# A change to a kernel

A Trainium2 kernel in raw Bass. Each change is traced through the code before it is run; then its result is given, and at the end why.

## The inputs

The reference program's inputs, by name, type and shape:

~~~text
x: float32 [12500, 16]
src: int32 [412500]
dst: int32 [412500]
edge_attr_16: float32 [412500, 16]
edge_attr_8: float32 [412500, 8]
node_vec1: float32 [12500, 1]
L0_gnn_W1: float32 [16, 256]
L0_gnn_b1: float32 [256]
L0_gnn_W2: float32 [256, 256]
L0_gnn_b2: float32 [256]
L0_gnn_root: float32 [16, 16]
L0_gnn_bias: float32 [16]
L0_gnn_gamma: float32 [16]
L0_gnn_beta: float32 [16]
L1_gnn_W_msg_tp: float32 [16, 8, 16]
L1_gnn_W_msg_lin: float32 [16, 16]
L1_gnn_W_upd_tp: float32 [16, 16, 16]
L1_gnn_W_upd_lin: float32 [16, 16]
~~~

## The kernel

This version passes the check below. Parts that the changes do not touch are left out, as marked.

~~~python
import math
from contextlib import ExitStack, contextmanager
import numpy as np
import concourse.bass as bass
from concourse import mybir
P = 128
D = 16
T = 8
GE = P * T
W = 2
WIDE = 4
ACT_TILES = 3
RING = 4
AHEAD = 3
TP = T - WIDE
TABLES = TP + 1
HR = P // D
HI = 2 * HR
# ... lines 19 to 21 left out
i32, i16 = mybir.dt.int32, mybir.dt.int16
ALU = mybir.AluOpType
ACT = mybir.ActivationFunctionType
X = mybir.AxisListType.X
def need(engine, sem, count):
    if isinstance(count, int) and count <= 0:
        return
    engine.wait_ge(sem, count)
def each(engine, count, body, head=2, tail=0):
    for c in range(head):
        body(c, c % 2, c // 2)
    assert (count - head - tail) % 2 == 0
    with engine.Fori(0, (count - head - tail) // 2) as i:
        for u in range(head, head + 2):
            body(i * 2 + u, u % 2, i + u // 2)
    for c in range(count - tail, count):
        body(c, c % 2, c // 2)
def each_ring(engine, count, body, ring=4, laps=1):
    for c in range(laps * ring):
        body(c, c % ring, c // ring)
    assert count % ring == 0
    with engine.Fori(0, count // ring - laps - 1) as i:
        for u in range(ring):
            body(i * ring + (laps * ring + u), u, i + laps)
    for u in range(ring):
        c = count - ring + u
        body(c, u, c // ring)
# ... lines 49 to 62 left out
        def sem(name):
            held.append(c.enter_context(nc.semaphore(name)))
            return held[-1]
        yield sem
        clear_all(nc, held)
class Shapes:
    def __init__(self, n, e):
        self.N, self.E = n, e
        self.FULL = e // GE
        self.G = 2 * math.ceil((self.FULL + 1) / 2)
        self.DUP = GE - e % GE
        assert self.FULL in (self.G - 1, self.G - 2) and self.G % 4 == 0
        self.chunks = [(g0, min(P, self.G - g0)) for g0 in range(0, self.G, P)]
        assert self.chunks[-1][0] < self.FULL
        self.B = math.ceil(n / P)
        self.REST = n - P * (self.B - 1)
        self.NC = math.ceil((self.B + W) / T)
        self.BP = T * self.NC
        self.QB = 4 * math.ceil(n / (4 * P))
# ... lines 82 to 87 stand in the diff
        assert self.FP * self.FC == n and self.FC % 4 == 0
def build(nc, x, src, dst, ea16, ea8, W1, b1, W2, b2, root, bias, gamma, beta,
          Wmsg, Wmsg_lin, Wupd, Wupd_lin, out):
    S = Shapes(x.shape[0], src.shape[0])
    with ExitStack() as ctx:
        def sb(name, shape, dt, c=ctx):
            return c.enter_context(nc.sbuf_tensor(name, shape, dt))
# ... lines 95 to 97 left out
        k.rows = nc.dram_tensor("gather_rows", (S.N, 2 * D), f32, kind="Internal").ap()
        k.dst_rows = nc.dram_tensor("dst_rows", (S.G, GE), i16, kind="Internal").ap()
# ... lines 100 to 105 stand in the diff
        k.ident = sb("ident", [P, P], f32)
        k.identb = sb("identb", [P, P], bf16)
        k.ones = sb("ones", [P, P], f32)
        k.pidx = sb("pidx", [P, 1], f32)
# ... lines 110 to 112 left out
        k.iota = sb("iota", [P, W * P], bf16)
        k.valid = sb("valid", [P, S.BP], f32)
# ... lines 115 to 122 stand in the diff
        k.bd_pre = sb("bd_pre", [P, T, 2 * D], f32)
        k.bd_lin = sb("bd_lin", [P, T, D], f32)
# ... lines 125 to 137 left out
        with semaphores(nc) as sem:
            setup(nc, S, k, sem, src, dst, x, W1, b1, W2, b2, root, bias, gamma, beta)
# ... lines 140 to 142 left out
        k.src_r = sb("src_r", [P, S.G, WIDE], f32)
# ... lines 144 to 159 left out
def setup(nc, S, k, sem, src, dst, x, W1, b1, W2, b2, root, bias, gamma, beta):
    G, chunks = S.G, S.chunks
    CH = len(chunks)
    HALF = S.NC // 2
    with ExitStack() as c:
        def sb(name, shape, dt):
            return c.enter_context(nc.sbuf_tensor(name, shape, dt))
        def ps(name):
            return c.enter_context(nc.psum_tensor(name, [P, 4, P], f32))
# ... lines 169 to 174 stand in the diff
        vals = sb("vals", [P, CH, 4], f32)
        diag = [sb(f"diag{i}", [P, 4, P], f32) for i in range(2)]
        span = sb("span", [P, 2, G], f32)
        smax = sb("smax", [P, 2], f32)
        smax_i = sb("smax_i", [P, 2], i32)
        smax_b = sb("smax_b", [P, 2], i32)
# ... lines 181 to 183 left out
        rows = sb("rows", [P, S.BP, 2 * D], f32)
        ps_d = [ps(f"ps_d{i}") for i in range(2)]
        ps_s = [ps(f"ps_s{i}") for i in range(2)]
        tab_in = [[sem(f"tab_in{w}{i}") for i in range(CH)] for w in "ds"]
        rows_out = sem("rows_out")
# ... lines 189 to 192 left out
        d_perm, s_perm = sem("d_perm"), sem("s_perm")
        diag_ready, spread, vals_out = sem("diag_ready"), sem("spread"), sem("vals_out")
# ... lines 195 to 200 stand in the diff
        block = c.enter_context(nc.Block())
        def real(i):
            g0, n = chunks[i]
            return min(S.FULL, g0 + n) - g0
        def landed(i):
            return 16 * (1 + chunks[i][1] - real(i))
        @block.sync
        def _(sp):
            sp.dma_start(nodes.w1[:, :], W1).then_inc(nodes.w_in, 16)
# ... lines 210 to 215 stand in the diff
                lo, hi = T * c0, min(T * c1, S.B - 1)
# ... lines 217 to 231 stand in the diff
            pool.memset(k.ident[:, :], 0.0).then_inc(cst0, 1)
            pool.memset(k.identb[:, :], 0.0).then_inc(cst0, 1)
            pool.memset(k.ones[:, :], 1.0).then_inc(cst0, 1)
# ... lines 235 to 240 left out
            pool.affine_select(out=k.valid[:, :], in_=k.valid[:, :], compare_op=ALU.is_ge, fill=0.0,
                               base=S.N - 1, pattern=[[-P, S.BP]], channel_multiplier=-1).then_inc(cst, 1)
            pool.iota(iota_i[:, :], pattern=[[1, W * P]], base=0, channel_multiplier=0).then_inc(cst, 1)
            pool.iota(pidx_i[:, :], pattern=[[0, 1]], base=0, channel_multiplier=1).then_inc(cst, 1)
# ... lines 245 to 249 left out
            for i, (g0, n) in enumerate(chunks):
# ... lines 251 to 253 left out
                if i == CH - 1:
                    last = flt[0][i]
# ... lines 256 to 263 left out
        def _(v):
# ... lines 265 to 272 left out
            def least_greatest(i):
                n = chunks[i][1]
                v.wait_ge(tab_in[0][i], landed(i))
                v.tensor_reduce(lohi[0:n, i, 0:1], raw[0][i][:, :], X, ALU.min)
                v.tensor_reduce(lohi[0:n, i, 1:2], raw[0][i][:, :], X, ALU.max).then_inc(reduced, 1)
            def spread_in(i):
                n = chunks[i][1]
                need(v, spread, i - 1)
                v.tensor_tensor(diag[i % 2][0:n, :, 0:n],
                                k.ident[0:n, 0:n].unsqueeze(1).broadcast_to([n, 4, n]),
                                vals[0:n, i, :].unsqueeze(2).broadcast_to([n, 4, n]), ALU.mult
                                ).then_inc(diag_ready, 1)
            def spread_out(i):
                g0, n = chunks[i]
                v.wait_ge(spread, i + 1)
                y = ps_s[i % 2]
# ... lines 289 to 296 stand in the diff
            v.wait_ge(nodes.pre_in, nodes.PRE)
            def body(ch, s, use):
                v.wait_ge(lin.done, ch + 1)
                y = lin.bank(s, 0)[:, :].rearrange("p (b w) -> p b w", w=2 * D)
                v.tensor_copy(rows[:, bass.ds(ch * T, T), D:2 * D], y[:, :, 0:D])
                v.tensor_tensor(k.agg[:, bass.ds(ch * T, T), :], y[:, :, D:2 * D],
                                k.bias[:, :].unsqueeze(1).broadcast_to([P, T, D]), ALU.add
                                ).then_inc(lin.taken, 1)
            each(v, S.NC, body, head=2 + S.NC % 2)
            v.wait_ge(reduced, CH)
# ... lines 307 to 329 left out
        def _(a):
            for i, (g0, n) in enumerate(chunks):
                for w, table in enumerate((dst, src)):
# ... lines 333 to 336 left out
                    for r in range(m, n):
                        a.dma_start(raw[w][i][r:r + 1, :],
                                    table[S.E - GE:S.E].rearrange("(g f) -> g f", f=GE)
                                    ).then_inc(tab_in[w][i], 16)
            def to_float(w, i, done):
                a.wait_ge(tab_in[w][i], landed(i))
                a.activation(flt[w][i][:, :], raw[w][i][:, :], ACT.Copy).then_inc(done, 1)
            def out_of_psum(i, table, banks, turned, taken):
                g0, n = chunks[i]
                a.wait_ge(turned, i + 1)
                for h in range(2):
                    last = a.activation(table[:, g0:g0 + n, 4 * h:4 * h + 4],
                                        banks[h][:, :, 0:n].rearrange("p t g -> p g t"), ACT.Copy)
                last.then_inc(taken, 1)
# ... lines 351 to 359 left out
            norm.scalar(a)
# ... lines 361 to 367 stand in the diff
            for i, (g0, n) in enumerate(chunks):
                pe.wait_ge(s_flt, i + 1)
                need(pe, ev_s, i)
                for t in range(T):
                    last = pe.transpose(ps_s[t // 4][:, t % 4, 0:n], flt[1][i][:, t::T], k.ident[0:n, 0:n])
                last.then_inc(tr_s, 1)
# ... lines 374 to 377 left out
                for t in range(T):
                    last = pe.transpose(ps_d[t // 4][:, t % 4, 0:n], flt[0][i][:, t::T], k.ident[0:n, 0:n])
                last.then_inc(tr_d, 1)
            pe.wait_ge(nodes.pre_in, nodes.PRE)
            pe.wait_ge(h_ready, 1)
            lin.tensor(pe, k.ident[:, :])
            pe.wait_ge(ev_s, CH)
            for i, (g0, n) in enumerate(chunks):
                pe.wait_ge(diag_ready, i + 1)
                need(pe, vals_out, i - 1)
                pe.matmul(ps_s[i % 2][:, :, 0:n], k.ones[0:n, :], diag[i % 2][0:n, :, 0:n],
                          start=True, stop=True).then_inc(spread, 1)
class NodesIn:
    def __init__(self, nc, S, k, sem, c):
        def sb(name, shape, dt):
# ... lines 393 to 403 stand in the diff
    def load_x(self, sp, x):
        S, k = self.S, self.k
# ... lines 406 to 409 left out
    def load_weights(self, sp, b1, W2, b2, root, bias, gamma, beta):
        k, packed, pre_in = self.k, self.packed, self.pre_in
        b2m = b2.rearrange("(i o) -> i o", o=D)
        for b in range(T):
            rows = slice(D * b, D * (b + 1))
# ... lines 415 to 424 stand in the diff
        sp.wait_ge(self.split, 1)
        for r, n in enumerate((0, 1, 2, 0, 1, 0)):
            sp.dma_start(self.k.W1p[D * r:D * (r + 1), :], self.part[n][:, :]).then_inc(self.packed, 16)
    def vector(self, v):
# ... lines 429 to 435 left out
        v.tensor_copy(part[2][:, :], r2[:, :]).then_inc(self.split, 1)
def clear_tables(engine, S, k, zeroed):
    n = S.N * D // 125
    per = [(s, min(512, n - s)) for s in range(0, n, 512)]
    for t in range(TP):
        flat = k.sums[t][0:S.N, :].rearrange("a b -> (a b)").rearrange("(p f) -> p f", p=125)
        for s, m in per:
            engine.dma_start(flat[:, s:s + m], k.zeros[0:125, 0:m]).then_inc(zeroed, 16)
        engine.dma_start(k.sums[t][S.N:, :], k.zeros[:, 0:D]).then_inc(zeroed, 16)
    engine.wait_ge(zeroed, 16 * TP * (len(per) + 1))
class Norm:
    def __init__(self, nc, S, sem, c, name):
        def sb(n, shape):
            return c.enter_context(nc.sbuf_tensor(f"{name}_{n}", shape, f32))
# ... lines 450 to 453 left out
    def vector(self, v, link, x, h):
        def over(t):
# ... lines 456 to 469 left out
class NodeLinear:
    def __init__(self, nc, S, sem, c, name, src, weights, width, last=None):
        self.last = last
        self.S, self.k_src, self.weights, self.width = S, src, weights, width
# ... lines 474 to 482 left out
    def bank(self, s, j):
# ... lines 484 to 522 left out
def layer0(nc, S, k, sem, c, ea16, n_passes):
    G = S.G
    def sb(name, shape, dt):
        return c.enter_context(nc.sbuf_tensor(name, shape, dt))
    def ps(name, shape, dt=f32):
        return c.enter_context(nc.psum_tensor(name, shape, dt))
# ... lines 529 to 532 left out
    hT = [sb(f"hT{s}", [P, 2, 512], f32) for s in range(2)]
    idx = [sb(f"idx{r}", [P, T], i32) for r in range(RING)]
    xg = [sb(f"xg{r}", [P, T, 2 * D], f32) for r in range(RING)]
    prod = [sb(f"prod{s}", [P, 2, D, D], f32) for s in range(2)]
    msg = [sb(f"msg{s}", [P, T, D], f32) for s in range(2)]
    msg_res = sb("msg_res", [P, T, D], f32)
# ... lines 539 to 568 stand in the diff
                def gather(g, r, use):
                    pool.wait_ge(q["idx_ready"], g + 1)
# ... lines 571 to 577 stand in the diff
                        ).then_inc(xg_in[r][t], 16)
                each_ring(pool, G, gather, RING)
# ... lines 580 to 582 left out
            def _(a):
                def indices(g, r):
                    need(a, q["multiplied"], 4 * (g - RING + 1))
                    a.activation(idx[r][:, :], k.src[:, bass.ds(g, 1), :].rearrange("p g t -> p (g t)"),
                                 ACT.Copy).then_inc(q["idx_ready"], 1)
                def edges_hi(g, s, use):
                    a.wait_ge(ea_in[s], 16 * (use + 1))
                    need(a, q["e_turned"], g)
                    a.activation(ea_parts[:, :, 0:3, :],
                                 ea[s][:, :, :].unsqueeze(2).broadcast_to([P, T, 3, D]),
                                 ACT.Copy).then_inc(q["e_hi"], 1)
                def edges_mid(g):
                    a.wait_ge(q["e_res"], g + 1)
                    a.activation(ea_parts[:, :, 3:5, :],
                                 ea_res[:, :, :].unsqueeze(2).broadcast_to([P, T, 2, D]),
                                 ACT.Copy).then_inc(q["e_mid"], 1)
# ... lines 599 to 627 left out
                def body(g, r, lap):
                    ahead = not isinstance(g, int)
                    s = r % 2
                    if ahead or g + 1 < G:
                        relu(g * 2 + 2, 0)
                        relu(g * 2 + 3, 1)
                    if ahead or g + 2 < G:
                        edges_T(g + 2, s)
                    if ahead or g + AHEAD < G:
                        indices(g + AHEAD, (r + AHEAD) % RING)
                    if ahead or g + 3 < G:
                        edges_hi(g + 3, 1 - s, lap * (RING // 2) + (r + 3) // 2)
                    msg_hi(g, s)
# ... lines 641 to 646 stand in the diff
                def turn(g):
                    pe.wait_ge(q["e_lo"], g + 1)
                    need(pe, q["eT_ready"], g)
                    for t in range(T):
                        last = pe.transpose(ps_e[:, t * P:(t + 1) * P],
                                            ea_parts[:, t, :, :].rearrange("p a f -> p (a f)"),
                                            k.identb[:, :])
                    last.then_inc(q["e_turned"], 1)
                def hidden(c, g, half, s):
                    if half == 0:
                        pe.wait_ge(q["eT_ready"], g + 1)
                    for j in range(2):
                        need(pe, q["relued"], 2 * (c - 1) + j + 1)
# ... lines 660 to 676 stand in the diff
                    pe.wait_ge(q["hot_ready"], g + 1)
                    need(pe, q["ps_a_free"], g)
                    for t in range(T):
                        for b in range(W):
                            last = pe.matmul(ps_a[:, b, :, :].rearrange("p a o -> p (a o)"),
                                             hot[s][:, t, b * P:(b + 1) * P],
                                             parts[s][:, t, :, :].rearrange("p a o -> p (a o)"),
# ... lines 684 to 704 stand in the diff
                link = chain(v, q["l0_dve"])
                set_windows(v, link, k, S.B, W, S.B)
                link(v.scalar_tensor_tensor(k.rel[:, :, :],
                                            k.win[:, :].unsqueeze(2).broadcast_to([P, G, T]), float(-P),
                                            k.dst[:, :, :], ALU.mult, ALU.add))
                def edges_res(g, s):
                    v.wait_ge(q["e_hi"], g + 1)
                    need(v, q["e_lo"], g)
                    v.tensor_tensor(ea_res[:, :, :], ea[s][:, :, :], ea_parts[:, :, 0, :],
                                    ALU.subtract).then_inc(q["e_res"], 1)
                    v.wait_ge(q["e_res"], g + 1)
                    v.sem_inc(q["ea_used"], 1)
                def edges_lo(g):
                    v.wait_ge(q["e_mid"], g + 1)
                    v.tensor_tensor(ea_parts[:, :, 5, :], ea_res[:, :, :], ea_parts[:, :, 3, :],
                                    ALU.subtract).then_inc(q["e_lo"], 1)
                def unit(g, r, u, lap):
# ... lines 722 to 728 stand in the diff
                                    ALU.mult).then_inc(q["multiplied"], 1)
                def sum_unit(g, s, u):
                    n = g * 4 + u
                    v.wait_ge(q["multiplied"], n + 1)
                    v.tensor_reduce(msg[s][:, 2 * u:2 * u + 2, :],
                                    prod[u % 2][:, :, :, :], X,
                                    ALU.add).then_inc(q["reduced0"], 1)
                def add_bias(g, s, r):
                    v.wait_ge(q["reduced0"], g * 4 + 4)
                    v.tensor_tensor(msg[s][:, :, :], msg[s][:, :, :], xg[r][:, :, D:2 * D],
                                    ALU.add).then_inc(q["msg_ready"], 1)
                def msg_residue(g, s):
                    v.wait_ge(q["m_hi"], g + 1)
                    need(v, q["m_lo"], g)
                    v.tensor_tensor(msg_res[:, :, :], msg[s][:, :, :], parts[s][:, :, 0, :],
                                    ALU.subtract).then_inc(q["m_res"], 1)
                def msg_lo(g, s):
                    v.wait_ge(q["m_mid"], g + 1)
                    v.tensor_tensor(parts[s][:, :, 2, :], msg_res[:, :, :], parts[s][:, :, 1, :],
                                    ALU.subtract).then_inc(q["m_lo"], 1)
                def one_hot(g, s, tiles):
                    if tiles[0] == 0:
                        need(v, q["scattered"], g - 1)
                    for t in tiles:
                        last = v.tensor_scalar(hot[s][:, t, :], k.iota[:, :],
                                               k.rel[:, bass.ds(g, 1), t:t + 1].rearrange("p g t -> p (g t)"),
# ... lines 755 to 760 stand in the diff
                        link(v.tensor_copy(src_i[:, :, :], k.src[:, :, TP:]))
                    if step == 1:
                        link(v.tensor_scalar(src_i[:, :, :], src_i[:, :, :], int(math.log2(HI)), None,
                                             ALU.arith_shift_right))
                        link(v.tensor_copy(k.src_col[:, :, :], src_i[:, :, :]))
                    if step == 2:
                        v.tensor_scalar_mul(k.minus_col[:, :, :], k.src_col[:, :, :], -1.0)
                        link(v.scalar_tensor_tensor(k.src_r[:, :, :], k.src_col[:, :, :], float(-HI),
                                                    k.src[:, :, TP:], ALU.mult, ALU.add))
                def add_window(g):
                    v.wait_ge(q["scattered"], g + 1)
                    need(v, q["added"], g)
                    v.tensor_reduce(win_sum[:, :, :], ps_a[:, :, :, :].rearrange("p w a o -> p w o a"), X,
                                    ALU.add).then_inc(q["ps_a_free"], 1)
                    at = v.value_load(k.win_i[0:1, bass.ds(g, 1)], min_val=0, max_val=S.B)
# ... lines 776 to 781 stand in the diff
                edges_lo(1)
                edges_res(2, 0)
                edges_lo(2)
                def body(g, r, lap):
                    ahead = not isinstance(g, int)
                    s = r % 2
                    unit(g, r, 0, lap)
                    unit(g, r, 1, lap)
                    sum_unit(g, s, 0)
                    unit(g, r, 2, lap)
                    sum_unit(g, s, 1)
                    unit(g, r, 3, lap)
                    sum_unit(g, s, 2)
                    sum_unit(g, s, 3)
                    add_bias(g, s, r)
                    if ahead or g + 3 < G:
                        edges_res(g + 3, 1 - s)
                    one_hot(g, s, (0, 1, 2, 3))
                    msg_residue(g, s)
                    one_hot(g, s, (4, 5, 6, 7))
# ... lines 802 to 811 stand in the diff
        clear_all(nc, [*q.values(), *ea_in, *(x for r in xg_in for x in r)])
def store_by_node(sp, S, rows, t, stored):
    sp.dma_start(rows[0:P * (S.B - 1), :].rearrange("(c p) f -> p c f", p=P),
                 t[:, 0:S.B - 1, :]).then_inc(stored, 16)
    sp.dma_start(rows[P * (S.B - 1):, :], t[0:S.REST, S.B - 1, :]).then_inc(stored, 16)
def between(nc, S, k, sem, c, Wmsg, Wmsg_lin, Wupd_lin):
    def sb(name, shape, dt=f32):
        return c.enter_context(nc.sbuf_tensor(name, shape, dt))
    B = S.B
# ... lines 821 to 829 left out
    ps_m = c.enter_context(nc.psum_tensor("ps_m", [P, 2, D], f32))
    lin = NodeLinear(nc, S, sem, c, "msg", k.h, bd_msg, P, last=NP4)
# ... lines 832 to 871 left out
    def _(v):
        link = chain(v, n["bt_dve"])
        def over(t, b0, b1):
# ... lines 875 to 967 left out
    def _(pe):
# ... lines 969 to 971 left out
        for i in range(2):
            last = pe.matmul(ps_m[:, 1, :], k.ones[:, :], sums[:, 1 + i, :], start=(i == 0), stop=(i == 1))
# ... lines 974 to 977 left out
def layer1(nc, S, k, sem, c, ea8, Wupd, n_passes):
    G, J = S.G, ea8.shape[1]
    NORM = float(1.0 / np.float32(np.sqrt(D * J)))
    def sb(name, shape, dt):
        return c.enter_context(nc.sbuf_tensor(name, shape, dt))
    def ps(name, shape, dt=f32):
        return c.enter_context(nc.psum_tensor(name, shape, dt))
# ... lines 985 to 1006 left out
    gap, iota_col, src_col, minus_col, src_r, acc = (
# ... lines 1008 to 1026 left out
    with nc.Fori(0, n_passes) as _:
        with nc.Block() as block:
            @block.sync
            def _(sp):
# ... lines 1031 to 1034 left out
                def load(g, s, use):
                    e0 = min(g * GE, S.E - GE) if isinstance(g, int) else g * GE
                    need(sp, q["mult1"], (g - 1) * 2)
                    need(sp, q["hotT_ready"], g - 1)
                    need(sp, q["same_ready"], g - 1)
                    need(sp, q["gathered"], (g - 1) * 2)
                    first = isinstance(g, int) and g == 0
                    if first:
                        rows_of_dst(g, s)
                        sp.wait_ge(q["l1_tables"], 1)
                    at = sp.value_load(k.win_i[0:1, bass.ds(g, 1)], min_val=0, max_val=P * (S.QB - 1))
                    sp.dma_start(q_win[s][:, :], k.q_rows[bass.ds(at, P), :]
                                 ).then_inc(in_sems["win_in"][s], 16)
                    sp.dma_start(ea[s][:, :, :].rearrange("p t f -> p (t f)"),
                                 ea8[bass.ds(e0, GE), :].rearrange("(p t) f -> p (t f)", t=T)
                                 ).then_inc(in_sems["e8_in"][s], 16)
                    if not first:
                        rows_of_dst(g, s)
                    sp.dma_start(src_row[s][:, 0:TP, :].rearrange("p t f -> p (t f)"),
                                 k.src_rows[bass.ds(g, 1), 0:TP * P].broadcast_to([P, TP * P])
                                 ).then_inc(in_sems["srow_in"][s], 16)
# ... lines 1056 to 1059 left out
                def body(g, s, use):
                    load(g, s, use)
                    if isinstance(g, int) and g == 3:
                        in_runs(k.xp, k.x_rows)
# ... lines 1064 to 1067 left out
                table = k.sums[TP][0:HI * S.LO, :].rearrange("(c r) f -> c (r f)", r=HI)
# ... lines 1069 to 1078 left out
            def _(v):
# ... lines 1080 to 1092 left out
                def same_source(g, s, use):
                    v.wait_ge(in_sems["srow_in"][s], 16 * (use + 1))
                    need(v, q["summed"], g - 1)
                    for t in range(TP):
                        last = v.tensor_scalar(same[s][:, t, :], src_row[s][:, t, :],
# ... lines 1098 to 1131 left out
                def columns(g, s):
                    need(v, q["wide_done"], g - 1)
                    for w in range(WIDE - ACT_TILES):
                        last = v.tensor_scalar(
# ... lines 1136 to 1138 left out
                def place(g, s):
                    need(v, q["wide_done"], g - 1)
                    v.wait_ge(q["half_lo"], g + 1)
                    for w in range(WIDE):
                        last = v.scalar_tensor_tensor(
# ... lines 1144 to 1157 left out
                def body(g, s, use):
                    ahead = not isinstance(g, int)
                    unit(g, s, 0, use)
                    if ahead or g >= 1:
                        residue(g - 1, 1 - s)
                    sum_unit(g, s, 0)
                    if ahead or g + 1 < G:
                        one_hot(g + 1, 1 - s, use if s == 0 else use + 1)
                    if ahead or g >= 2:
                        rows_to(g - 2, s)
                    unit(g, s, 1, use)
                    if ahead or g >= 1:
                        low(g - 1, 1 - s)
                        half_low(g - 1, 1 - s)
                    sum_unit(g, s, 1)
                    if ahead or g >= 1:
                        place(g - 1, 1 - s)
                    if ahead or g >= 1:
                        columns(g - 1, 1 - s)
                    if ahead or g + 1 < G:
                        same_source(g + 1, 1 - s, use if s == 0 else use + 1)
# ... lines 1179 to 1191 left out
            def _(a):
# ... lines 1193 to 1206 left out
                def hi(g, s):
# ... lines 1208 to 1223 left out
                def rows_out(g, r):
                    a.activation(row[r][:, 0:TP], row_f[r % 2][:, 0:TP], ACT.Identity, bias=k.trash[:, 0:1]
                                 ).then_inc(q["row_ready"], 1)
                def squares(g):
                    need(a, q["wide_done"], g - 1)
                    need(a, q["col_ready_act"], g)
                    for n in range(ACT_TILES):
                        last = a.activation(square[:, n, :], iota_col[:, :], ACT.Square,
# ... lines 1232 to 1238 left out
                def body(g, r, lap):
                    s = r % 2
                    silu(g, s)
                    hi(g, s)
                    half_high(g, s)
                    squares(g)
                    mid(g, s)
                    if not isinstance(g, int) or g >= 1:
                        total_out(g - 1, (r - 1) % RING)
                        rows_out(g - 1, (r - 1) % RING)
                    columns(g, s)
# ... lines 1250 to 1257 left out
            def _(pe):
                pe.wait_ge(q["l1_tables"], 1)
                def gather(g, s, use):
                    pe.wait_ge(q["hotT_ready"], g + 1)
                    pe.wait_ge(in_sems["win_in"][s], 16 * (use + 1))
                    for u in range(2):
                        need(pe, q["mult1"], g * 2 + u - 1)
                        for w in range(4):
                            t = 4 * u + w
                            for part in range(3):
                                last = pe.matmul(ps_q[u][:, w, :, :].rearrange("p h j -> p (h j)"),
# ... lines 1269 to 1299 left out
                def body(g, s, use):
                    gather(g, s, use)
                    if not isinstance(g, int) or g >= 2:
                        sum_wide(g - 2, s)
                    if not isinstance(g, int) or g >= 1:
                        sum_rows(g - 1, 1 - s)
# ... lines 1306 to 1333 left out
def finish(nc, S, k, sem, c, out):
    FP, FC = S.FP, S.FC
    NF = math.ceil(FC / T)
    SPLIT = ((0, 2 * T), (2 * T, 6 * T), (6 * T, FC))
# ... lines 1338 to 1341 left out
    def sb(name, shape):
        return c.enter_context(nc.sbuf_tensor(name, shape, f32))
    def ps(name, shape):
        return c.enter_context(nc.psum_tensor(name, shape, f32))
# ... lines 1346 to 1348 left out
    hT = [sb(f"hTn{i}", [P, FP]) for i in range(2)]
# ... lines 1350 to 1373 left out
    tab_in = [[sem(f"tab_in{h}{t}") for t in range(TABLES)] for h in range(len(SPLIT))]
# ... lines 1375 to 1382 left out
    def load(engine, h, t, i):
        c0, c1 = SPLIT[h]
        p0, n = (0, S.FS[0])[i], S.FS[i]
        runs = k.sums[t][0:S.N, :].rearrange("(p c) f -> p c f", p=FP)
        to = acc if t == 0 else part[t - 1]
        engine.dma_start(to[p0:p0 + n, c0:c1, :], runs[p0:p0 + n, c0:c1, :]).then_inc(tab_in[h][t], 16)
# ... lines 1389 to 1559 left out
~~~

## The check

Each version is built for the chip and then run in the instruction-level simulator with its race detector on. The run must end, and the outputs must be finite and agree with the reference within bounds. A version can fail by a data race, a semaphore race, a deadlock, NaN or inf, wrong values, a read of memory that it has not written, or a refusal by the build. The simulator fills memory that was never written with NaN and refuses most reads of bytes that still belong to an earlier tile. The race detector takes semaphore waits and drains, with what follows from them, as order. Queue order serves between TensorE's matmuls and transposes, except in the row-tile case below; on another engine it does not order a compute instruction's write after an earlier compute instruction's read, whatever the distance. It also counts as data races, when nothing orders them, two engines on one PSUM bank and 32-partition quadrant, reads included; two matmuls from different row tiles of one tiling mode into one bank and quadrant; and two Pool instructions in which different Q7 cores both read or both write the same 16 partitions, the cores being counted from each operand's start partition. A wait on an engine's compute instruction covers its earlier compute instructions. Most reads of SBUF or PSUM bytes last written under another tensor's name are refused, padding included.

## Change 1, to the kernel above

~~~diff
--- before.py
+++ after.py
@@ -82,6 +82,7 @@
         self.LC = 2 * math.ceil(math.ceil(n / HI) / 4)
         self.LO = math.ceil(n / HI)
         assert self.LC <= 512 and HI * self.LO <= n + P
+        self.KC = math.ceil(math.ceil(n / HI) / P)
         self.FP = 125
         self.FC = n // self.FP
         self.FS = (112, self.FP - 112)
@@ -100,6 +101,7 @@
         k.src_rows = nc.dram_tensor("src_rows", (S.G, GE), i16, kind="Internal").ap()
         k.sums = [nc.dram_tensor(f"sums{t}", (S.N + P, D), f32, kind="Internal").ap()
                   for t in range(TABLES)]
+        k.col_rows = nc.dram_tensor("col_rows", (S.G, P), f32, kind="Internal").ap()
         k.q_rows = nc.dram_tensor("q_rows", (P * S.QB, 3 * P), bf16, kind="Internal").ap()
         k.h_rows, k.x_rows = (nc.dram_tensor(n, (S.N, D), f32, kind="Internal").ap()
                               for n in ("h_rows", "x_rows"))
@@ -115,8 +117,8 @@
         k.zeros = sb("zeros", [P, 512], f32)
         k.W1p = sb("W1p", [96, 256], bf16)
         k.b1 = sb("b1c", [P, 2], f32)
-        k.W2_io = sb("W2io", [P, 2, 256], f32)
         k.W2 = sb("W2s", [P, 2, 256], f32)
+        k.b2_oi = sb("b2_oi", [1, D, D], f32)
         k.bias = sb("biasb", [P, D], f32)
         k.gamma = sb("gammab", [P, D], f32)
         k.beta = sb("betab", [P, D], f32)
@@ -169,6 +171,8 @@
         raw = [[sb(f"raw{w}{i}", [n, GE], i32) for i, (g0, n) in enumerate(chunks)] for w in "ds"]
         flt = [[sb(f"flt{w}{i}", [n, GE], f32) for i, (g0, n) in enumerate(chunks)] for w in "ds"]
         perm = [[sb(f"perm{w}{i}", [n, T, P], i16) for i, (g0, n) in enumerate(chunks)] for w in "ds"]
+        col_i = sb("col_i", [P, CH, P], i32)
+        col = sb("col", [P, CH, P], f32)
         lohi = sb("lohi", [P, CH, 2], f32)
         lohi_i = sb("lohi_i", [P, CH, 2], i32)
         blk = sb("blk", [P, CH, 2], f32)
@@ -195,6 +199,7 @@
         tr_d, tr_s = sem("tr_d"), sem("tr_s")
         ev_d, ev_s = sem("ev_d"), sem("ev_s")
         h_ready, stored = sem("h0_ready"), sem("rows_stored")
+        shifted, col_ready = sem("src_shifted"), sem("src_col_ready")
         nodes = NodesIn(nc, S, k, sem, c)
         norm = Norm(nc, S, sem, c, "ln0")
         lin = NodeLinear(nc, S, sem, c, "pre", k.h, k.bd_pre, 2 * D)
@@ -210,6 +215,15 @@
             nodes.load_x(sp, x)
             nodes.load_weights(sp, b1, W2, b2, root, bias, gamma, beta)
             nodes.parts_out(sp)
+            for i, (g0, n) in enumerate(chunks):
+                sp.wait_ge(s_perm, i + 1)
+                sp.dma_start(k.src_rows[g0:g0 + n, :],
+                             perm[1][i][:, :, :].rearrange("g t p -> g (t p)")).then_inc(rows_out, 16)
+                sp.wait_ge(d_perm, i + 1)
+                sp.dma_start(k.dst_rows[g0:g0 + n, :],
+                             perm[0][i][:, :, :].rearrange("g t p -> g (t p)")).then_inc(rows_out, 16)
+                sp.wait_ge(col_ready, i + 1)
+                sp.dma_start(k.col_rows[g0:g0 + n, :], col[0:n, i, :]).then_inc(rows_out, 16)
             sp.wait_ge(h_copied, 1)
             for c0, c1 in ((0, HALF), (HALF, S.NC)):
                 sp.wait_ge(lin.taken, c1)
@@ -217,15 +231,8 @@
                 sp.dma_start(k.rows[P * lo:P * hi, :].rearrange("(c p) f -> p c f", p=P),
                              rows[:, lo:hi, :]).then_inc(stored, 16)
             sp.dma_start(k.rows[P * (S.B - 1):, :], rows[0:S.REST, S.B - 1, :]).then_inc(stored, 16)
-            for i, (g0, n) in enumerate(chunks):
-                sp.wait_ge(s_perm, i + 1)
-                sp.dma_start(k.src_rows[g0:g0 + n, :],
-                             perm[1][i][:, :, :].rearrange("g t p -> g (t p)")).then_inc(rows_out, 16)
-                sp.wait_ge(d_perm, i + 1)
-                sp.dma_start(k.dst_rows[g0:g0 + n, :],
-                             perm[0][i][:, :, :].rearrange("g t p -> g (t p)")).then_inc(rows_out, 16)
             sp.wait_ge(stored, 48)
-            sp.wait_ge(rows_out, 32 * CH)
+            sp.wait_ge(rows_out, 48 * CH)
         @block.gpsimd
         def _(pool):
             nodes.gpsimd(pool)
@@ -289,8 +296,16 @@
                 v.tensor_copy(k.first[:, g0:g0 + n], y[:, 0, 0:n])
                 v.tensor_copy(k.first_node[:, g0:g0 + n], y[:, 2, 0:n])
                 v.tensor_copy(span[:, :, g0:g0 + n], y[:, 1::2, 0:n]).then_inc(vals_out, 1)
+            def columns_of_last_tile(i):
+                n = chunks[i][1]
+                v.wait_ge(tab_in[1][i], landed(i))
+                v.tensor_scalar(col_i[0:n, i, :], raw[1][i][:, T - 1::T], int(math.log2(HI)), None,
+                                ALU.arith_shift_right).then_inc(shifted, 1)
+                v.wait_ge(shifted, i + 1)
+                v.tensor_copy(col[0:n, i, :], col_i[0:n, i, :]).then_inc(col_ready, 1)
             for i in range(CH):
                 least_greatest(i)
+                columns_of_last_tile(i)
             v.wait_ge(nodes.x_in, 32)
             norm.vector(v, link, k.x, k.h)
             v.sem_inc(h_ready, 1)
@@ -361,7 +376,8 @@
             lin.scalar(a)
             a.wait_ge(nodes.packed, nodes.ALL)
             a.activation(k.W2[:, :, :].rearrange("p j (o i) -> p j o i", i=D),
-                         k.W2_io[:, :, :].rearrange("p j (i o) -> p j o i", o=D), ACT.Copy)
+                         nodes.W2_io[:, :, :].rearrange("p j (i o) -> p j o i", o=D), ACT.Copy)
+            a.activation(k.b2_oi[0:1, :, :], nodes.b2_io[0:1, :, :].rearrange("a i o -> a o i"), ACT.Copy)
         @block.tensor
         def _(pe):
             pe.wait_ge(cst, 6)
@@ -393,11 +409,13 @@
             return c.enter_context(nc.sbuf_tensor(name, shape, dt))
         self.S, self.k = S, k
         self.w1, self.r1, self.r2 = (sb(f"w1_{n}", [D, 256], f32) for n in ("raw", "r1", "r2"))
+        self.W2_io = sb("W2io", [P, 2, 256], f32)
+        self.b2_io = sb("b2_io", [1, D, D], f32)
         self.part = [sb(f"w1part{i}", [D, 256], bf16) for i in range(3)]
         self.cleared, self.w_in, self.x_in, self.pre_in, self.packed, self.dve, self.split = (
             sem(n) for n in ("cleared", "w_in", "x_in", "pre_in", "packed", "sn_dve", "w1split"))
         self.PRE = 16 * (2 * T + 1)
-        self.ALL = 16 * (5 + 6)
+        self.ALL = 16 * (6 + 6)
     def gpsimd(self, pool):
         pool.memset(self.k.x[:, self.S.B - 1:, :], 0.0).then_inc(self.cleared, 1)
         pool.memset(self.k.bd_pre[:, :, :], 0.0).then_inc(self.cleared, 1)
@@ -415,10 +433,11 @@
             sp.dma_start(k.bd_pre[rows, b, 0:D], b2m).then_inc(pre_in, 16)
             sp.dma_start(k.bd_pre[rows, b, D:2 * D], root).then_inc(pre_in, 16)
         sp.dma_start(k.bias[:, :], bias.partition_broadcast(P)).then_inc(pre_in, 16)
+        sp.dma_start(self.b2_io[0:1, :, :], b2.rearrange("(a i o) -> a i o", a=1, o=D)).then_inc(packed, 16)
         for j in range(2):
             sp.dma_start(k.b1[:, j:j + 1],
                          b1[j * P:(j + 1) * P].rearrange("(p a) -> p a", a=1)).then_inc(packed, 16)
-        sp.dma_start(k.W2_io[:, :, :], W2.rearrange("(j p) n -> p j n", p=P)).then_inc(packed, 16)
+        sp.dma_start(self.W2_io[:, :, :], W2.rearrange("(j p) n -> p j n", p=P)).then_inc(packed, 16)
         for t, w in ((k.gamma, gamma), (k.beta, beta)):
             sp.dma_start(t[:, :], w.partition_broadcast(P)).then_inc(packed, 16)
     def parts_out(self, sp):
@@ -539,30 +558,63 @@
     parts = [sb(f"parts{s}", [P, T, 3, D], bf16) for s in range(2)]
     hot = [sb(f"hot{s}", [P, T, W * P], bf16) for s in range(2)]
     win_sum = sb("win_sum", [P, W, D], f32)
+    rows_in = sb("rows_in", [P, S.KC, HI * 2 * D], f32)
+    node_hi, node_lo = (sb(f"node_{n}", [P, S.KC * HI, D], f32r) for n in ("hi", "lo"))
+    col_b = sb("col_b", [P, P], f32)
+    hot_c = sb("hot_c", [P, S.KC, P], f32r)
+    lane = sb("lane", [P, S.KC], f32)
+    picked = sb("picked", [P, HI, D], f32)
     src_i = sb("src_int", [P, G, WIDE], i32)
     ps_e = ps("ps_e", [96, GE], bf16)
     ps_h = [ps(f"ps_h{j}", [P, 512]) for j in range(2)]
     ps_w = [ps(f"ps_w{u}", [P, 2, D, D]) for u in range(4)]
-    ps_a = ps("ps_a", [P, W, 3, D])
+    ps_all = ps("ps_a", [P, 512])
+    ps_a = ps_all[:, 0:W * 3 * D].rearrange("p (w a o) -> p w a o", w=W, a=3)
+    ps_n = ps_all[:, P:P + HI * D]
     names = ("l0_dve ea_used e_hi e_res e_mid e_lo e_turned eT_ready hmm relued wmm multiplied "
              "reduced0 idx_ready msg_ready m_hi m_res m_mid m_lo hot_ready scattered ps_a_free added "
-             "gathers_begun zeroed").split()
+             "gathers_begun zeroed node_clear node_in node_hi_ready node_ready col_in col_free hot_c_ready "
+             "picked_ready dense_x").split()
     q = {n: sem(n) for n in names}
     ea_in = [sem(f"ea_in{s}") for s in range(2)]
     xg_in = [[sem(f"xg_in{r}{t}") for t in range(T)] for r in range(RING)]
     first_windows(nc, k, sem, c_ := ExitStack(), "l0", k.first)
     c_.close()
+    full = S.N // (P * HI)
+    rest = S.N // HI - full * P
+    over = S.N % HI
+    assert full == S.KC - 1 and 0 < rest < P
+    def dense(r, lap):
+        return r == RING - 1 and not (isinstance(lap, int) and lap == 0)
     with nc.Fori(0, n_passes) as _:
         with nc.Block() as block:
             @block.sync
             def _(sp):
-                def load(g, s, use):
+                def load(g, r, lap):
+                    s = r % 2
                     e0 = min(g * GE, S.E - GE) if isinstance(g, int) else sp.snap(g * GE)
                     need(sp, q["ea_used"], g - 1)
                     sp.dma_start(ea[s][:, :, :].rearrange("p t f -> p (t f)"),
                                  ea16[bass.ds(e0, GE), :].rearrange("(p t) f -> p (t f)", t=T)
                                  ).then_inc(ea_in[s], 16)
-                each(sp, G, load, tail=2)
+                    if dense(r, lap):
+                        sp.wait_ge(q["col_free"], lap)
+                        sp.dma_start(col_b[:, :], k.col_rows[bass.ds(g, 1), :].broadcast_to([P, P])
+                                     ).then_inc(q["col_in"], 16)
+                    if isinstance(g, int) and g == 2:
+                        sp.wait_ge(q["node_clear"], 1)
+                        flat = P * HI * full
+                        sp.dma_start(rows_in[:, 0:full, :],
+                                     k.rows[0:flat, :].rearrange("(k p r) f -> p k (r f)", p=P, r=HI)
+                                     ).then_inc(q["node_in"], 16)
+                        sp.dma_start(rows_in[0:rest, full, :],
+                                     k.rows[flat:flat + HI * rest, :].rearrange("(p r) f -> p (r f)", r=HI)
+                                     ).then_inc(q["node_in"], 16)
+                        if over:
+                            sp.dma_start(rows_in[rest:rest + 1, full, 0:over * 2 * D],
+                                         k.rows[flat + HI * rest:, :].rearrange("(p r) f -> p (r f)", r=over)
+                                         ).then_inc(q["node_in"], 16)
+                each_ring(sp, G, load, RING)
                 clear_tables(sp, S, k, q["zeroed"])
             @block.gpsimd
             def _(pool):
@@ -571,7 +623,7 @@
                     need(pool, q["msg_ready"], g - RING + 1)
                     pool.wait_ge(q["e_turned"], g + 1)
                     pool.sem_inc(q["gathers_begun"], 1)
-                    for t in range(T):
+                    for t in range(T - 1 if dense(r, use) else T):
                         pool.indirect_dma_start(
                             xg[r][:, t, :], None, k.rows,
                             bass.IndirectOffsetOnAxis(ap=idx[r][:, t:t + 1], axis=0)
@@ -641,6 +693,11 @@
                     msg_mid(g, s)
                     if ahead or g + 3 < G:
                         edges_mid(g + 3)
+                    if isinstance(g, int) and g == 3:
+                        a.wait_ge(q["node_in"], 16 * (2 + (over > 0)))
+                        a.activation(node_hi[:, :, :],
+                                     rows_in[:, :, :].rearrange("p k (r f) -> p (k r) f", f=2 * D)[:, :, 0:D],
+                                     ACT.Copy).then_inc(q["node_hi_ready"], 1)
                 each_ring(a, G, body, RING)
             @block.tensor
             def _(pe):
@@ -660,17 +717,22 @@
                         pe.matmul(ps_h[j][:, :], k.W1p[:, j * P:(j + 1) * P],
                                   eT[s][:, half * 512:(half + 1) * 512],
                                   start=True, stop=True).then_inc(q["hmm"], 1)
-                def edge_weights(c, half, units):
+                def edge_weights(c, half, units, biased=False):
                     pe.wait_ge(q["relued"], 2 * c + 2)
                     for u in units:
                         need(pe, q["multiplied"], 2 * c + u - 3)
                         bank = ps_w[2 * half + u]
                         for w in range(2):
                             col = (2 * u + w) * P
+                            to = bank[:, w, :, :].rearrange("p i o -> p (i o)")
+                            with_b2 = biased and 4 * half + 2 * u + w == T - 1
                             for j in range(2):
-                                last = pe.matmul(bank[:, w, :, :].rearrange("p i o -> p (i o)"),
-                                                 hT[half][:, j, col:col + P], k.W2[:, j, :],
-                                                 start=(j == 0), stop=(j == 1))
+                                last = pe.matmul(to, hT[half][:, j, col:col + P], k.W2[:, j, :],
+                                                 start=(j == 0), stop=(j == 1 and not with_b2))
+                            if with_b2:
+                                last = pe.matmul(to, k.ones[0:1, :],
+                                                 k.b2_oi[0:1, :, :].rearrange("a o i -> a (o i)"),
+                                                 start=False, stop=True)
                         last.then_inc(q["wmm"], 1)
                 def scatter(g, s):
                     pe.wait_ge(q["m_lo"], g + 1)
@@ -684,21 +746,34 @@
                                              start=(t == 0 and b == 0), stop=(t == T - 1),
                                              skip_group_check=True)
                     last.then_inc(q["scattered"], 1)
+                def gather_dense(g, lap):
+                    pe.wait_ge(q["hot_c_ready"], lap)
+                    pe.wait_ge(q["node_ready"], 1)
+                    need(pe, q["ps_a_free"], g)
+                    for c in range(S.KC):
+                        for n, table in enumerate((node_hi, node_lo)):
+                            pe.matmul(ps_n, hot_c[:, c, :],
+                                      table[:, c * HI:(c + 1) * HI, :].rearrange("p r f -> p (r f)"),
+                                      start=(c == 0 and n == 0), stop=(c == S.KC - 1 and n == 1),
+                                      skip_group_check=True)
                 turn(0)
                 hidden(0, 0, 0, 0)
                 turn(1)
-                def body(g, s, use):
+                def body(g, r, lap):
                     ahead = not isinstance(g, int)
+                    s = r % 2
                     hidden(g * 2 + 1, g, 1, s)
                     edge_weights(g * 2, 0, (0, 1))
                     if ahead or g + 1 < G:
                         hidden(g * 2 + 2, g + 1, 0, 1 - s)
-                    edge_weights(g * 2 + 1, 1, (0, 1))
+                    edge_weights(g * 2 + 1, 1, (0, 1), dense(r, lap))
                     if ahead or g + 2 < G:
                         turn(g + 2)
+                    if dense(r + 1, lap):
+                        gather_dense(g, lap)
                     if ahead or g >= 1:
                         scatter(g - 1, 1 - s)
-                each(pe, G, body, head=4, tail=2)
+                each_ring(pe, G, body, RING)
                 scatter(G - 1, 1)
             @block.vector
             def _(v):
@@ -722,7 +797,10 @@
                     n = g * 4 + u
                     v.wait_ge(q["wmm"], n + 1)
                     for t in (2 * u, 2 * u + 1):
-                        v.wait_ge(xg_in[r][t], 16 * (lap + 1))
+                        if t == T - 1 and dense(r, lap):
+                            v.wait_ge(q["dense_x"], lap)
+                        else:
+                            v.wait_ge(xg_in[r][t], 16 * (lap + 1))
                     need(v, q["reduced0"], n - 1)
                     v.tensor_tensor(prod[u % 2][:, :, :, :], ps_w[u][:, :, :, :],
                                     xg[r][:, 2 * u:2 * u + 2, 0:D].unsqueeze(2).broadcast_to([P, 2, D, D]),
@@ -755,6 +833,30 @@
                                                None, ALU.is_equal)
                     if tiles[-1] == T - 1:
                         last.then_inc(q["hot_ready"], 1)
+                def one_hot_columns(lap):
+                    v.wait_ge(q["col_in"], 16 * lap)
+                    for c in range(S.KC):
+                        last = v.tensor_scalar(hot_c[:, c, :], col_b[:, :], lane[:, c:c + 1], None, ALU.is_equal)
+                    last.then_inc(q["hot_c_ready"], 1)
+                    v.wait_ge(q["hot_c_ready"], lap)
+                    v.sem_inc(q["col_free"], 1)
+                def pick_rows(g, lap):
+                    v.wait_ge(q["scattered"], g)
+                    v.scalar_tensor_tensor(
+                        picked[:, :, :], k.iota[:, 0:HI].unsqueeze(2).broadcast_to([P, HI, D]),
+                        k.src_r[:, bass.ds(g + 1, 1), WIDE - 1],
+                        ps_n.rearrange("p (r f) -> p r f", f=D), ALU.is_equal, ALU.mult
+                        ).then_inc(q["picked_ready"], 1)
+                    v.wait_ge(q["picked_ready"], lap)
+                    v.tensor_reduce(xg[RING - 1][:, T - 1, 0:D],
+                                    picked[:, :, :].rearrange("p r f -> p f r"), X, ALU.add
+                                    ).then_inc(q["dense_x"], 1)
+                def node_tables():
+                    v.wait_ge(q["node_hi_ready"], 1)
+                    v.tensor_tensor(node_lo[:, :, :],
+                                    rows_in[:, :, :].rearrange("p k (r f) -> p (k r) f", f=2 * D)[:, :, 0:D],
+                                    node_hi[:, :, :].bitcast(f32), ALU.subtract).then_inc(q["node_ready"], 1)
+                    v.memset(xg[RING - 1][:, T - 1, D:], 0.0)
                 def source_tables(step):
                     if step == 0:
                         v.tensor_scalar(k.gap[:, :, :], k.src[:, :, 0:TP], k.trash[:, 0:1], None, ALU.subtract)
@@ -776,6 +878,10 @@
                     v.wait_ge(q["ps_a_free"], g + 1)
                     v.tensor_tensor(k.agg[:, bass.ds(at, W), :], k.agg[:, bass.ds(at, W), :],
                                     win_sum[:, :, :], ALU.add).then_inc(q["added"], 1)
+                v.memset(rows_in[:, full, :], 0.0).then_inc(q["node_clear"], 1)
+                for c in range(S.KC):
+                    v.tensor_scalar_add(lane[:, c:c + 1], k.pidx[:, :], float(P * c))
+                v.sem_inc(q["col_free"], 1)
                 edges_res(0, 0)
                 edges_lo(0)
                 edges_res(1, 1)
@@ -802,10 +908,16 @@
                     msg_lo(g, s)
                     if ahead or g + 3 < G:
                         edges_lo(g + 3)
+                    if dense(r + 2, lap):
+                        one_hot_columns(lap)
+                    if dense(r + 1, lap):
+                        pick_rows(g, lap)
                     if ahead or g >= 1:
                         add_window(g - 1)
-                    if isinstance(g, int) and g >= G - RING:
-                        source_tables(g - (G - RING))
+                    if isinstance(g, int) and g < 3:
+                        source_tables(g)
+                    if isinstance(g, int) and g == 3:
+                        node_tables()
                 each_ring(v, G, body, RING)
                 add_window(G - 1)
                 v.wait_ge(q["added"], G)
~~~

### Trace

1. Hunks in order.
   - Shapes gains `KC`; build gains DRAM `col_rows` (S.G, P) f32.
   - `k.W2_io` moves to NodesIn, and `b2_oi` [1, 16, 16] is added.
   - Setup gains `col_i`, `col`, `shifted` and `col_ready`. The row stores move ahead of `h_copied`, and the final count becomes 48 * CH.
   - The Vector engine gets `columns_of_last_tile`. The Scalar engine copies W2 and b2. `ALL` becomes 16 * 12.
   - Layer 0 gains `rows_in`, `node_hi/lo`, `col_b`, `hot_c`, `lane` and `picked`. `ps_a` becomes a view of `ps_all`, beside `ps_n`. Nine semaphores are added.
   - `load` uses `each_ring`, the gather skips tile 7 on dense groups, and the Scalar engine makes `node_hi`.
   - TensorE gets a b2 matmul and `gather_dense`, and its loop becomes `each_ring`.
   - The Vector engine gets `one_hot_columns`, `pick_rows` and `node_tables`, and `source_tables` moves to g = 0, 1, 2.

2. Setup counts. Per chunk there are now three stores of 16 each, so 48 * CH matches. `packed` gets b2 (1), b1 (2), W2 (1), gamma and beta (2), then six part copies: 12 transfers, which agrees with `16 * (6 + 6)`. `h_ready` and the `lin` chain do not depend on SP instructions after `parts_out` in the printed lines, so moving the stores earlier adds no visible cycle there. The producers of `s_perm` and `d_perm` are partly left out.

3. `columns_of_last_tile(i)`: it waits `tab_in[1][i]` at `landed(i)` and shifts raw int32 into `col_i`. It then increments `shifted`, waits i + 1 and copies to `col`. SP waits `col_ready` i + 1 before storing. The read after write is covered by `v.wait_ge(shifted, i + 1)`.

4. b2 operands. `b2_io` is loaded under `packed`, and the Scalar engine waits `nodes.ALL` before the copy to `b2_oi`. The matmul has K = 1 with `k.ones[0:1, :]` and a 256-column rhs, into the same 1 KiB half bank, with `start=False` after two matmuls of the same group. Does it bias the right tile? 4*half + 2*u + w = 7 needs half 1, u 1, w 1, which is tile T - 1. Correct.

5. PSUM space: `ps_e` 2 KiB, `ps_h` two banks, `ps_w` four, `ps_all` one, so eight banks in all. HI = 2 * 128/16 = 16, so `ps_n` is columns 128 to 383 and `ps_a` is columns 0 to 95. They are disjoint but in one bank, so the first `start=True` of either group clears the other's written bits, as the Trainium skill's PSUM page says. The groups are issued one after another, not interleaved, so the cleared bits cost no partial sum. Engine conflicts on that bank depend on the waits of step 7.

6. Which trips are dense? `dense(r, lap)` needs r == 3 and a lap other than int 0. `each_ring` runs g = 0..3 as lap 0, then a Fori whose lap is i + 1, then the last four. The first dense group is g = 7, lap 1.
   - `one_hot_columns(1)` runs in the Vector body at g = 5, where r + 2 = 7 mod RING is not taken: r = 1 gives r + 2 = 3.
   - `gather_dense` and `pick_rows` run in the bodies at r = 2, so g = 6, lap 1.
   - `col_free` holds 1 from the initial `sem_inc`, so SP's wait at g = 7 passes once SP reaches it. `col_in` 16 then satisfies `one_hot_columns(1)`. SP's g = 7 load needs `ea_used` >= 6, given by `edges_res(5)`, which the Vector engine runs in body 2. It arrives in time.

7. Does `gather_dense(6, 1)` ever pass its waits? TensorE at g = 6 executes, in this order:
   - `hidden`, `edge_weights` and `turn(8)`;
   - `if dense(r + 1, lap): gather_dense(g, lap)`;
   - `scatter(g - 1, 1 - s)`, which is scatter(5).

   Inside `gather_dense` stands `need(pe, q["ps_a_free"], g)`, so `ps_a_free` >= 6.
   - The only printed increment is the `tensor_reduce` in `add_window`, one per call. add_window(h) brings the count to h + 1.
   - A count of 6 therefore needs add_window(5).
   - add_window(5) begins `v.wait_ge(q["scattered"], g + 1)`, so `scattered` >= 6.
   - `scattered` rises by one per `scatter`. Before this point TensorE has issued scatter(0) in body 1 through scatter(4) in body 5: five increments.
   - The sixth is scatter(5), which stands after the blocked wait on the same queue.

8. Could another path raise either semaphore? Existing `scatter(g)` uses `need(pe, q["ps_a_free"], g)`, so scatter(5) needs five, which is consistent with a count starting at zero. The wait in `gather_dense` uses the body's g while the scatter beside it is g - 1, so it asks for one window too many. `add_window` is called only in body g as `add_window(g - 1)` and once after the loop. The Vector engine in body 6 stands first at `pick_rows`, whose `v.wait_ge(q["scattered"], g)` also wants 6. It is held by the same missing scatter(5), so neither engine can move. No seed increment of `ps_a_free` appears in the prologue, which the diff shows incrementing `node_clear` and `col_free`.

9. Does something earlier in time fail instead?
   - `rows_in`'s last slab is cleared, and `node_clear` orders SP's load after it. The Scalar engine waits 16 * (2 + (over > 0)).
   - `node_lo` follows `node_hi_ready`.
   - The memset of `xg[3][:, 7, D:]` at g = 3 follows add_bias(3), a read on the same engine. `msg_residue` waits `m_hi`, which follows `msg_ready`, so that write is ordered.
   - `source_tables` at g < 3 reads `k.src`, and `k.src_r` is ready before `pick_rows`.
   - `iota` in bf16 holds 0 to 15 exactly.
   - `scalar_tensor_tensor` has a single PSUM tensor input. `hot_c` and the tables are all f32r, each written in that dtype by compute instructions.

   No printed line refuses or races before group 6. The SBUF total cannot be formed, since some of the allocations stand in left-out lines.

10. Weighing. The cycle in step 7 is met in the first pass at g = 6 on every schedule: TensorE waits for `ps_a_free` 6, the Vector engine waits for `scattered` 6, and scatter(5) sits behind TensorE's wait. Nothing found earlier is certain or likely. The forecast is a deadlock.

Verdict before the run: it deadlocks (chance of passing: 3 in 100).

### Result

The version deadlocked.

~~~text
DeadlockException: Deadlock detected!
simulate(): machine quiescent with 34 timeline(s) still parked — deadlock:
  core 0 I-1434: parked on SemWait { wait: SyncWait { sync_type: semaphore, id: 151, ant_name: Some("hmm"), wait_mode: sem_ge_reg, wait_value: None, wait_reg: Some("Activation_tmp_1431") }, receive_overhead_ns: 8 }
  core 0 I-2089: parked on SemWait { wait: SyncWait { sync_type: semaphore, id: 164, ant_name: Some("ps_a_free"), wait_mode: sem_ge_reg, wait_value: None, wait_reg: Some("PE_tmp_1866") }, receive_overhead_ns: 29 }
~~~

## Trying a fix

Step 7 found this. The message, which prints two of 34 parked timelines, shows TensorE's I-2089 on `ps_a_free` and the Scalar engine's I-1434 on `hmm`, raised by TensorE's later `hidden`. The repair needs count g - 1, keeping `gather_dense` before the scatter whose count `pick_rows` awaits.

~~~diff
--- before.py
+++ after.py
@@ -750,5 +750,5 @@
                     pe.wait_ge(q["hot_c_ready"], lap)
                     pe.wait_ge(q["node_ready"], 1)
-                    need(pe, q["ps_a_free"], g)
+                    need(pe, q["ps_a_free"], g - 1)
                     for c in range(S.KC):
                         for n, table in enumerate((node_hi, node_lo)):
~~~

At g = 6 the wait asks for five, which add_window(4) supplies in the Vector engine's body 5, so scatter(5) can issue. That count covers the last read of the shared bank. `pick_rows` waits for scatter(g - 1), issued after the dense matmuls, and scatter(g) waits for the window sum behind that pick. The risk is a fault in the dense path that the deadlock hid: float32r values, the K = 1 matmul, or left-out lines. Chance of passing: 85 in 100.

The patched version passed the check.

The pass confirms that count g - 1 lets `gather_dense` and the scatter behind it proceed, and that the simulator accepts the dense path; the patched version was not run on a chip. The patch cures the fault without extra order: scatter(g - 1) asks for the same count just afterwards. It gives up no part of the change.

## Why change 1 failed

TensorE runs its stream in order, so a wait cannot be met by work queued behind it. Before the change nothing stood between one scatter and the next that asked for a newer window than the scatter itself did. A chip would hang too: semaphore waits hold its engines, and the Trainium skill's page on debugging hangs lists unsatisfiable waits as a cause.

The trace in hindsight. Step 7 decided it, with the right wait and the right counts.

Step 8 is false in "The Vector engine in body 6 stands first at `pick_rows`". Before that call stands `edges_res(g + 3, 1 - s)`, here edges_res(9), which waits for `e_hi` 10. The tenth increment is edges_hi(9) in the Scalar engine's body 6, after relu(15), which likely waits for hidden(15) in TensorE's body 7; the body of `relu` is not printed. The Vector engine is therefore likely held at edges_res(9), and step 10 repeats the mistake in its pair of waits. The cycle stands without it.

The ordering of the `xg` memset in step 9 rests partly on left-out Scalar engine lines. The pass of the patched version settles the bank sharing of step 5 and the b2 matmul of step 4 for the simulator.

To carry over. When a new step is put before an existing one on an engine's queue, count which increments its wait needs and check that none depends on work issued later on that same queue, here a wait on g placed ahead of the scatter of g - 1.
